# A change to a kernel

A Trainium2 kernel in raw Bass. Each change is traced through the code before it is run; then its result is given, and at the end why.

## The inputs

The reference program's inputs, by name, type and shape:

~~~text
x: float32 [8, 512, 256]
ctx_768: float32 [8, 64, 192]
L0_xattn_ln1_w: float32 [256]
L0_xattn_ln1_b: float32 [256]
L0_xattn_ln2_w: float32 [192]
L0_xattn_ln2_b: float32 [192]
L0_xattn_ln3_w: float32 [256]
L0_xattn_ln3_b: float32 [256]
L0_xattn_Wq: float32 [256, 256]
L0_xattn_Wkv: float32 [192, 512]
L0_xattn_Wproj: float32 [256, 256]
L0_xattn_bproj: float32 [256]
L0_xattn_W1: float32 [256, 1024]
L0_xattn_b1: float32 [1024]
L0_xattn_W2: float32 [1024, 256]
L0_xattn_b2: float32 [256]
L1_xattn_Wq1: float32 [256, 1024]
L1_xattn_Wk1: float32 [256, 1024]
L1_xattn_Wv1: float32 [256, 1024]
L1_xattn_Wo1: float32 [1024, 256]
L1_xattn_bo1: float32 [256]
L1_xattn_Wq2: float32 [256, 1024]
L1_xattn_Wk2: float32 [192, 1024]
L1_xattn_Wv2: float32 [192, 1024]
L1_xattn_Wo2: float32 [1024, 256]
L1_xattn_bo2: float32 [256]
L1_xattn_Wp: float32 [256, 2048]
L1_xattn_bp: float32 [2048]
L1_xattn_Wf: float32 [1024, 256]
L1_xattn_bf: float32 [256]
L1_xattn_g1: float32 [256]
L1_xattn_b1: float32 [256]
L1_xattn_g2: float32 [256]
L1_xattn_b2: float32 [256]
L1_xattn_g3: float32 [256]
L1_xattn_b3: float32 [256]
~~~

## The kernel

This version passes the check below. Parts that the changes do not touch are left out, as marked.

~~~python
import numpy as np
import concourse.bass as bass
from concourse import mybir
from concourse.alu_op_type import AluOpType as ALU
from contextlib import ExitStack
from functools import partial
FP = mybir.dt.float32
FR = mybir.dt.float32r
ACT = mybir.ActivationFunctionType
AX = mybir.AxisListType
NB, NT, C, CC, NK, FF = 8, 512, 256, 192, 64, 1024
EPS = 1e-5
P_LN1W, P_LN1B, P_LN2W, P_LN2B, P_LN3W, P_LN3B = 0, 2, 4, 6, 8, 10
# ... lines 14 to 30 left out
class Line:
    def __init__(self, eng, sem):
        self.eng, self.sem, self.count, self.items, self.seen = eng, sem, 0, [], {}
    def wait(self, *marks):
        for m in marks:
            if m is None:
                continue
            sem, n = m
            if self.seen.get(sem.name, 0) >= n:
                continue
            self.seen[sem.name] = n
            self.items.append((0, self.eng.wait_ge, (sem, n), {}))
    def quiet(self, f, *a, **k):
        self.items.append((0, f, a, k))
    def do(self, f, *a, **k):
        self.items.append((1, f, a, k))
        self.count += 1
        return (self.sem, self.count)
# ... lines 49 to 55 left out
class Port:
    def __init__(self, sem):
        self.sem, self.count = sem, 0
    def start(self, line, out, in_):
        line.items.append((16, line.eng.dma_start, (out, in_), {}))
        line.items[-1] = (0, start_dma, (line.eng, out, in_, self.sem), {})
        self.count += 16
        return (self.sem, self.count)
def start_dma(eng, out, in_, sem):
    eng.dma_start(out, in_).then_inc(sem, 16)
def build(nc, x, ctx_in, par, con, bias, wts, out):
    es = ExitStack()
    with es:
        R = es.enter_context(nc.sbuf_tensor("R", [128, NR], FR))
        F = es.enter_context(nc.sbuf_tensor("F", [128, NF], FP))
        PS = es.enter_context(nc.psum_tensor("PS", [128, 4096], FP))
        xs = nc.dram_tensor("xs", [NB, NT, C], FP, kind="Internal").ap()
# ... lines 73 to 75 left out
        pe = Line(nc.tensor, sem("pe_done"))
        act = Line(nc.scalar, sem("act_done"))
        dve = Line(nc.vector, sem("dve_done"))
# ... lines 79 to 113 left out
        free = [[] for _ in range(8)]
        def barrier():
            marks = [ln.last() for ln in (pe, act, dve, pool)] + [(p.sem, p.count) for p in ports if p.count]
            for ln in lines:
                ln.wait(*marks)
# ... lines 119 to 126 left out
            one(o, L[0], Rr[1], False, False, share=share)
            return one(o, L[1], Rr[0], False, stop, mark, share=share)
        def rnd(line, o, i):
            if line is act:
                return act.do(nc.scalar.activation, o, i, ACT.Identity)
            if line is dve:
                return dve.do(nc.vector.tensor_copy, o, i)
            return pool.do(nc.gpsimd.tensor_scalar, o, i, 1.0, 1.0, ALU.mult, ALU.mult)
        def rest(line, o, i, hi):
            return line.do(line.eng.tensor_tensor, o, i, f32(hi), ALU.subtract)
        ident = fa.take(128)
        prm = fa.take(NPAR)
        ve = fa.take(4)
        rstd = fa.take(4)
        mhalf = fa.take(4)
        stt = fa.take(4, 6)
        mv = fa.take(4, 2)
        X = [fa.take(4, C) for _ in range(2)]
        brow = fa.take(C)
        xt = fa.take(4, C)
        xf = xt.rearrange("p a b -> p (a b)").rearrange("p (a b) -> p a b", a=2)
        ns = [pair(2, NT) for _ in range(2)]
        slot = [ra.take(4096) for _ in range(3)]
        slot_read = [None] * 4
        c_in = pt_c.start(sp, ident, con[:, K_ID:K_ID + 128])
        c_in = pt_c.start(sp, prm, par)
        k_mh = pool.do(nc.gpsimd.memset, mhalf, -0.5)
        def view(t, b):
            return t[b].rearrange("(p q) c -> p q c", p=128)
        x_ready = {}
        x_free = [None] * 4
        sto = [None] * 4
        stored = {}
        def load_x(b, src):
            sp.wait(x_free[b % len(X)], sto[b % len(X)], stored.get(b))
            x_ready[b] = pt_x[b % len(X)].start(sp, X[b % len(X)], view(src, b))
# ... lines 163 to 169 stand in the diff
            for q in range(4):
                m = dve.do(nc.vector.bn_stats, stt[:, q, :], src[:, q, 0:n])
            dve.wait(m)
            for q in range(4):
                m = dve.do(nc.vector.bn_aggr, mv[:, q, :], stt[:, q, :])
            dve.wait(m)
            m = dve.do(nc.vector.tensor_scalar, ve, mv[:, :, 1], EPS, None, ALU.add)
            pool.wait(m, k_mh)
            m = pool.do(nc.gpsimd.tensor_tensor, rstd, ve, mhalf, ALU.pow)
            dve.wait(m)
            for q in range(4):
                m = dve.do(nc.vector.tensor_scalar, xt[:, q, 0:n], src[:, q, 0:n], mv[:, q, 0:1],
                           rstd[:, q:q + 1], ALU.subtract, ALU.mult)
# ... lines 183 to 190 stand in the diff
                pe.wait(ready, *free[b0 + k])
                for q in range(4):
                    f = pe.do if q == 3 else pe.quiet
                    m = f(nc.tensor.transpose, bank(b0 + k)[:, 128 * q:128 * q + 128],
                          xt[:, q, 128 * k:128 * k + 128], ident)
            act.wait(m)
            for k in range(2):
                ln["b"] = act.do(nc.scalar.activation, xf[:, k, :], bank(b0 + k), ACT.Identity,
                                 scale=prm[:, wcol + k:wcol + k + 1], bias=prm[:, bcol + k:bcol + k + 1])
# ... lines 200 to 209 stand in the diff
        def take_bias(i):
            sp.wait(ln["bias"])
            b_in[0] = pt_b.start(sp, brow, bias[i].partition_broadcast(128))
        w = {}
        def place(key):
            at = {"w1": 1, "w2": 2, "q1": 0, "k1": 3, "v1": 1, "o1": 2, "q2": 3, "k2": 0, "v2": 1, "o2": 2, "f": 1}
            if key == "p":
                return shaped(slot[0], 0, (2, 2 * FF)), shaped(slot[3], 0, (2, 2 * FF)), (0, 3)
            if key in at:
                i, off, n = at[key], 0, 2048
                dims = (8, C) if key in ("w2", "o1", "o2", "f") else (2, 1024)
            else:
                i = 0
                off, n, dims = {"kv": (0, 1024, (2, 512)), "q": (2048, 512, (2, C)), "proj": (3072, 512, (2, C))}[key]
            return shaped(slot[i], off, dims), shaped(slot[i], off + n, dims), (i,)
        def split(key):
            return place(key)[0:2]
        def fetch(keys, stage, used):
            n_st = stage.shape[1] // 512
            jobs, loaded = [], {}
            marks = {key: {} for key in keys}
            for key in keys:
                hi, lo, slots = place(key)
                src = wts[key]
                rows, cols = src.shape
                for k in range((rows + 127) // 128):
                    n = min(128, rows - 128 * k)
                    for c0 in range(0, cols, 512):
                        c1 = min(cols, c0 + 512)
                        st = stage[0:n, 512 * (len(jobs) % n_st):512 * (len(jobs) % n_st) + c1 - c0]
                        jobs.append((key, hi[0:n, k, c0:c1], lo[0:n, k, c0:c1],
                                     src[128 * k:128 * k + n, c0:c1], st, slots))
            def load(i):
                if i < len(jobs):
                    sp.wait(*used[i % n_st])
                    loaded[i] = pt_w[i % n_st].start(sp, jobs[i][4], jobs[i][3])
# ... lines 246 to 248 left out
            def step(i):
                key, hi, lo, _, st, slots = jobs[i]
                dve.wait(loaded[i], *[slot_read[j] for j in slots])
                h = rnd(dve, hi, st)
                eng = pool if i % 3 == 0 else dve
                eng.wait(h)
                m = rest(eng, lo, st, hi)
                used[i % n_st] = [m]
                marks[key][eng is pool] = m
# ... lines 258 to 260 left out
        def run(steps):
            while steps:
                steps.pop(0)()
        first_n = {}
        def opening(bi, wcol, bcol, b0):
            def rows():
                take_bias(bi)
                load_x(0, xs)
            def norm_a():
                ln_a(0)
            def norm_b():
                ln_b(b0, wcol, bcol, ln["a"])
                first_n[0] = ln_c(0)
            return [rows, norm_a, norm_b]
        def o_proj(W, wk, slots, ready, b, last, dst, b0=6):
            for half in range(2):
                m = o_half(W, wk, slots, ready, b, half, b0 + half)
            if last:
                store_x(b, dst, x_ready[b])
                x_free[b % len(X)] = x_ready[b]
            return m
        def o_half(W, wk, slots, ready, b, half, bk):
# ... lines 283 to 288 left out
            xv = X[b % len(X)][:, 2 * half:2 * half + 2, :]
            dve.wait(m, x_ready[b])
            x_ready[b] = dve.do(nc.vector.tensor_tensor, xv,
                                bank(bk).rearrange("p (a c) -> p a c", a=2), xv, ALU.add)
            free[bk] = [x_ready[b]]
            return m
        def phase1():
            Wq, Wk, Wp = split("q"), split("kv"), split("proj")
            sel = ra.take(4, 128)
            yd = pair(2, NB, 2, NK)
            X.extend(fa.take(4, C) for _ in range(2))
# ... lines 300 to 304 left out
            self_ = X[2][:, 0:2, :].rearrange("p a b -> p (a b)").rearrange("p (a b) -> p a b", a=4)
            pst = [stage[:, 1024 * i:1024 * i + 1024] for i in range(2)]
            SQ = [fa.take(32) for _ in range(2)]
            SR = [fa.take(32) for _ in range(2)]
            M = fa.take(4, 128)
            OFs, SF, RS = [fa.take(NT) for _ in range(2)], fa.take(NT), fa.take(NT)
            q_s = [pair(NT) for _ in range(3)]
            k_s = [pair(512) for _ in range(3)]
            v_s = [pair(4, 128) for _ in range(3)]
# ... lines 314 to 316 left out
            o_s = [pair(NT) for _ in range(4)]
# ... lines 318 to 321 left out
            cx = X[1][:, :, 0:CC]
            cin = pt_x[1].start(sp, cx, ctx_in.rearrange("b s c -> (b s) c").rearrange("(q p) c -> p q c", p=128))
            load_x(0, x)
            run(fetch(("kv", "q", "proj"), stage, [[] for _ in range(4)]))
            dve.wait(m)
            for v in v_s:
                rnd(dve, v[0][:, :, 64:128], m2f)
                dve.do(nc.vector.memset, f32(v[1])[:, :, 64:128], 0.0)
            c_ready = rnd(dve, sel, self_)
# ... lines 331 to 339 left out
            for k, n in ((0, 128), (1, 64)):
                m = act.do(nc.scalar.activation, xf[0:n, k, :], bank(k)[0:n, :], ACT.Identity,
                           scale=prm[0:n, P_LN2W + k:P_LN2W + k + 1], bias=prm[0:n, P_LN2B + k:P_LN2B + k + 1])
                dve.wait(m)
                h = rnd(dve, yn[0][0:n, k, :], xf[0:n, k, :])
                dve.wait(h)
                l = rest(dve, yn[1][0:n, k, :], xf[0:n, k, :], yn[0][0:n, k, :])
                dve.wait(l)
                for part in range(2):
                    for d in range(2):
                        y = dve.do(nc.vector.tensor_copy, yd[part][0:n, k, :, d, :],
                                   f32(yn[part])[0:n, k, :].rearrange("p (b s) -> p b s", b=NB))
            ln["xt_free"] = [l]
            x_free[1] = a
            x_free[2] = c_ready
            for g in range(2):
# ... lines 356 to 360 left out
                h = rnd(act, KT[0][:, g, :], bank(2 + g))
                dve.wait(h)
                kt_ready = rest(dve, KT[1][:, g, :], bank(2 + g), KT[0][:, g, :])
            ln_a(0)
            ln_b(6, P_LN1W, P_LN1B, ln["a"])
            n_ready = {0: ln_c(0)}
            for i in range(6):
                free[i] = [act.last()]
            NU = 2 * NB
            q_rdy, k_rdy, v_rdy, nm_rdy, o_rdy = {}, {}, {}, {}, {}
# ... lines 371 to 376 left out
            def A(w_, bk):
                b, g = divmod(w_, 2)
                s = w_ % 3
                pe.wait(n_ready[b], *w["q"], *free[bk])
# ... lines 381 to 383 left out
                if g == 1:
                    n_free[b % 2] = m
                act.wait(m, c_done.get(w_ - 3))
                h = rnd(act, q_s[s][0], bank(bk))
                dve.wait(h)
                q_rdy[w_] = rest(dve, q_s[s][1], bank(bk), q_s[s][0])
# ... lines 390 to 398 left out
            def V(b, bk):
# ... lines 400 to 404 left out
                h = rnd(act, VF[0], bank(bk)[:, 0:256])
                dve.wait(h)
                vf["rdy"] = rest(dve, VF[1], bank(bk)[:, 0:256], VF[0])
# ... lines 408 to 416 left out
            def B(u, q, bk):
# ... lines 418 to 421 left out
                r = dve.do(nc.vector.tensor_reduce, M[:, q, 0:8], bank(bk).rearrange("p (a b) -> p a b", a=8),
                           AX.X, ALU.max)
# ... lines 424 to 450 left out
            def Ph(t, j, e):
                pool.wait(e, d_done.get((t - 1, j)))
                return rnd(pool, both(P[0], j), pst[j])
            def Pl(t, j, h):
                dve.wait(h)
                p_rdy[t, j] = st_free[j] = rest(dve, both(P[1], j), pst[j], both(P[0], j))
            def D(d, j):
                s, k, bk = d % 3, d % 2, 4 + j
                pe.wait(p_rdy[d, j], v_rdy[d], *free[bk])
                for i in range(2):
                    pp = 2 * j + i
                    m = mm3(bank(bk), [v[:, pp, :] for v in v_s[s]], [v[:, pp, :] for v in P], i == 0, i == 1,
                            mark=(i == 1))
                d_done[d, j] = d_done[d] = m
                half = slice(64 * j, 64 * j + 64)
                act.wait(m, norm.get(("m1", d - 1)))
                e1 = act.do(nc.scalar.activation, SF[half, :], bank(bk)[64:128, :], ACT.Identity)
                act.wait(o_rdy.get(d - 2))
                e2 = act.do(nc.scalar.activation, OFs[k][half, :], bank(bk)[0:64, :], ACT.Identity)
                free[bk] = [e2]
                norm["e2", d] = e2
                if j == 1:
                    sp.wait(e1, norm.get(("r", d - 2)))
                    norm["m1", d] = pt_1[k].start(sp, SQ[k], SF[0:128:16, :])
            def N1(d):
                k = d % 2
                dve.wait(norm["m1", d], norm.get(("m2", d - 2)))
                m = dve.do(nc.vector.reciprocal, SR[k], SQ[k])
                norm["r", d] = m
                sp.wait(m)
                norm["m2", d] = m2_ = pt_2[k].start(sp, sd[k].rearrange("(p k) -> p k", k=32), SR[k])
                sp.wait(m2_, norm.get(("mul", d - 1)))
                norm["m3", d] = pt_3[k].start(sp, RS, sd[k].rearrange("(h n) -> h n", h=8).unsqueeze(1)
                                              .to_broadcast([8, 16, NT]))
            def N2(d):
                s, k = d % 4, d % 2
                dve.wait(norm["m3", d], norm["e2", d])
                m = dve.do(nc.vector.tensor_tensor, OFs[k], OFs[k], RS, ALU.mult)
                norm["mul", d] = m
                pool.wait(m, e_done.get(d - 4))
                h = rnd(pool, o_s[s][0], OFs[k])
                pool.wait(h)
                o_rdy[d] = rest(pool, o_s[s][1], OFs[k], o_s[s][0])
            ok = lambda v: 0 <= v < NU
            st_free, e_done = [None, None], {}
            ahead = fetch(("w1", "w2"), fa.take(512), [[]])
            for s in range(-2, NU + 4):
# ... lines 498 to 503 stand in the diff
                    Pl(d, 1, late)
                    D(d, 0)
                if ok(t):
                    h0 = Ph(t, 0, ex)
                if ok(w_):
                    A(w_, 2)
                if ok(u):
                    B(u, 0, 6)
                    B(u, 1, 7)
                    if u % 2 == 0:
                        V(u // 2, 3)
                if ok(d - 1):
                    N1(d - 1)
# ... lines 517 to 549 stand in the diff
        def mlp(gated, wcol, bcol, names, src, dst):
            W1, W2 = split(names[0]), split(names[1])
            hf = [fa.take(NT) for _ in range(3)]
# ... lines 553 to 558 stand in the diff
            h_rdy, o_done, hfree, gfree = {}, {}, {}, {}
            per = 2 if gated else 1
            nb = {"n": 0}
            def up(n):
                b, m_ = divmod(n, 8)
                pe.wait(n_ready[b], *w[names[0]])
                bks = []
                for g in range(per):
                    bk = nb["n"] % 4
                    nb["n"] += 1
                    bks.append(bk)
                    c0 = FF * g + 128 * m_
                    pe.wait(*free[bk])
                    for k in range(2):
                        m = mm3(bank(bk), [v[:, k, c0:c0 + 128] for v in W1], [v[:, k, :] for v in ns[b % 2]],
                                k == 0, k == 1, mark=(k == 1))
                slot_read[1] = m
                if m_ == 7:
                    n_free[b % 2] = m
                s = n % 3
                if gated:
                    act.wait(m, gfree.get(n - 3))
                    g = act.do(nc.scalar.activation, gf[s], bank(bks[1]), ACT.Gelu,
                               bias=prm[:, P_FBP + 8 + m_:P_FBP + 9 + m_])
                    dve.wait(g, hfree.get(n - 3))
                    h = dve.do(nc.vector.scalar_tensor_tensor, out=hf[s], in0=bank(bks[0]),
                               scalar=prm[:, P_FBP + m_:P_FBP + m_ + 1], in1=gf[s], op0=ALU.add, op1=ALU.mult)
                    gfree[n] = h
                    free[bks[0]], free[bks[1]] = [h], [g]
                else:
                    act.wait(m, hfree.get(n - 3))
                    h = act.do(nc.scalar.activation, hf[s], bank(bks[0]), ACT.Gelu,
                               bias=prm[:, P_FB1 + m_:P_FB1 + m_ + 1])
                    free[bks[0]] = [h]
                pool.wait(h, o_done.get(n - 4))
                hh = rnd(pool, hs[n % 4][0], hf[s])
                dve.wait(hh)
                h_rdy[n] = hfree[n] = rest(dve, hs[n % 4][1], hf[s], hs[n % 4][0])
            def down(n):
                b, m_ = divmod(n, 8)
                o0 = 4 + 2 * (b % 2)
                pe.wait(h_rdy[n], *w[names[1]])
                if m_ == 0:
                    pe.wait(*free[o0], *free[o0 + 1])
                for q in range(4):
                    o = bank(o0 + q // 2)[:, 256 * (q % 2):256 * (q % 2) + 256]
                    lhs = [v[:, 128 * q:128 * q + 128] for v in hs[n % 4]]
                    m = mm3(o, lhs, [v[:, m_, :] for v in W2], m_ == 0 and q % 2 == 0, m_ == 7,
                            mark=(q == 3), share=True)
                o_done[n] = slot_read[2] = m
                if m_ == 7:
                    dve.wait(m, x_ready[b])
                    for i in range(2):
                        xv = X[b % len(X)][:, 2 * i:2 * i + 2, :]
                        r = dve.do(nc.vector.tensor_tensor, xv,
                                   bank(o0 + i).rearrange("p (a c) -> p a c", a=2), xv, ALU.add)
                        free[o0 + i] = [r]
                    x_free[b % len(X)] = r
                    store_x(b, dst, r)
            for n in range(N + 2):
                if n < N:
# ... lines 620 to 634 stand in the diff
                    at[n]()
                if n > 40 and len(ahead) > 4:
                    ahead.pop(0)()
            run(ahead)
        def phase3():
            Wq, Wk, Wv, Wo = split("q1"), split("k1"), split("v1"), split("o1")
            ka, kb, qa, qb = [[[ra.take(NT) for _ in range(2)] for _ in range(2)] for _ in range(4)]
            v_s = [pair(4, 2, 192) for _ in range(2)]
            P = pair(4, 2 * NT)
            o_s = [pair(NT) for _ in range(2)]
            wk = fa.take(6 * 512)
            pst = [wk[:, 1024 * i:1024 * i + 1024] for i in range(2)]
            OA, OB = wk[:, 2048:2560], wk[:, 2560:3072]
            RS = fa.take(NT)
            M = fa.take(4, 128)
            SQ, SR = [fa.take(8) for _ in range(2)], [fa.take(8) for _ in range(2)]
            top, low = slice(0, 64), slice(64, 128)
            z = pool.do(nc.gpsimd.memset, M, 0.0)
            for i in range(2):
                pool.do(nc.gpsimd.memset, f32(v_s[i][0][:, :, :, 64:128]), 1.0)
                v0 = pool.do(nc.gpsimd.memset, f32(v_s[i][1][:, :, :, 64:128]), 0.0)
            k0 = {}
            def clear(i):
                for h in range(2):
                    dve.do(nc.vector.memset, f32(qb[i][h])[low, :], 0.0)
                    m = dve.do(nc.vector.memset, f32(kb[i][h])[low, :], 0.0)
                dve.wait(m)
# ... lines 662 to 667 stand in the diff
            q_rdy, k_rdy, v_rdy, nm_rdy, o_rdy, norm = {}, {}, {}, {}, {}, {}
            c_done, p_rdy, p_free, e_done, ka_rdy = {}, {}, {}, {}, {}
            ex = {"n": 0, "st": [None, None]}
            nmr = {"red": None}
            identity = ACT.Identity
            def QK(u, b0, parts):
                b, p = divmod(u, 8)
                i = u % 2
                pe.wait(n_ready[b], *w["q1"], *w["k1"])
                for n in parts:
                    W = (Wq, Wk)[n]
                    pe.wait(*free[b0 + n])
                    for k in range(2):
                        m = mm3(bank(b0 + n), [v[:, k, 128 * p:128 * p + 128] for v in W],
                                [v[:, k, :] for v in ns[b % 2]], k == 0, k == 1, mark=(k == 1))
                    slot_read[3 * n] = m
                    if n == 0:
                        act.wait(m, c_done.get(u - 2))
                        for h in range(2):
                            src = bank(b0)[64 * h:64 * h + 64, :]
                            hi = act.do(nc.scalar.activation, qa[i][h][top, :], src, identity)
                            q2 = act.do(nc.scalar.activation, qa[i][h][low, :], src, identity)
                            dve.wait(q2)
                            r = dve.do(nc.vector.tensor_tensor, qb[i][h][top, :], src,
                                       f32(qa[i][h])[top, :], ALU.subtract)
                        q_rdy[u] = [q2, r]
                        free[b0] = [q2, r]
                    else:
                        act.wait(m)
                        for h in range(2):
                            src = bank(b0 + 1)[64 * h:64 * h + 64, :]
                            hi = act.do(nc.scalar.activation, ka[i][h][top, :], src, identity)
                            pool.wait(hi)
                            k2 = rnd(pool, kb[i][h][top, :], f32(ka[i][h])[top, :])
                            dve.wait(hi)
                            r = dve.do(nc.vector.tensor_tensor, ka[i][h][low, :], src,
                                       f32(ka[i][h])[top, :], ALU.subtract)
# ... lines 705 to 708 left out
            def V(u, bk):
# ... lines 710 to 713 left out
                pe.wait(n_ready[b], *w["v1"], *free[bk])
# ... lines 715 to 721 left out
                if p == 6 and half == 1:
                    n_free[b % 2] = m
# ... lines 724 to 729 left out
                for e in range(2):
                    r = rest(dve, v_s[s][1][:, 2 * half:2 * half + 2, :, 128 * e:128 * e + 64],
# ... lines 732 to 735 left out
            def B(u, q, b0):
# ... lines 737 to 741 left out
                r = dve.do(nc.vector.tensor_reduce, M[:, q, 0:128:64], bank(b0, 2).rearrange("p (a b) -> p a b", a=2),
                           AX.X, ALU.max)
# ... lines 744 to 775 left out
            def Pj(t, j, n, e):
                pool.wait(e, p_free.get((t - 1, j)))
                return rnd(pool, P[0][:, j, :], pst[n])
            def Pl(t, j, n, h):
                dve.wait(h)
                l = rest(dve, P[1][:, j, :], pst[n], P[0][:, j, :])
                p_rdy[t, j] = l
                ex["st"][n] = l
            def D(d, j):
                s = (d // 2) % 2
                i = d % 2
                pe.wait(p_rdy[d, j], v_rdy[d // 2, j // 2])
                if j == 0:
                    pe.wait(*free[4], *free[5])
                vh, vl = v_s[s]
                for h in range(2):
                    cs = slice(64 * h, 64 * h + 128)
                    ph, pl = [v[:, j, NT * h:NT * h + NT] for v in P]
                    m = mm3(bank(4 + h), (vh[:, j, i, cs], vl[:, j, i, cs]), (ph, pl), j == 0, j == 3,
                            mark=(h == 1))
                p_free[d, j] = m
                if j == 3:
                    k = d % 2
                    act.wait(m, norm.get(("m1", d - 1)), *w["o1"])
                    act.do(nc.scalar.activation, OB[64:65, :], bank(4)[64:65, :], identity)
                    e1 = act.do(nc.scalar.activation, OB[0:1, :], bank(5)[0:1, :], identity)
                    act.wait(o_rdy.get(d - 1))
                    act.do(nc.scalar.activation, OA[0:64, :], bank(4)[0:64, :], identity)
                    e2 = act.do(nc.scalar.activation, OA[64:128, :], bank(5)[64:128, :], identity)
                    free[4] = free[5] = [e2]
                    sp.wait(e1, norm.get(("r", d - 2)))
                    pt_1[k].start(sp, SQ[k][0:64, :], OB[64:65, :])
                    norm["m1", d] = pt_1[k].start(sp, SQ[k][64:128, :], OB[0:1, :])
                    norm["e2"] = e2
            def N1(d):
                k = d % 2
                dve.wait(norm["m1", d], norm.get(("m2", d - 2)))
                m = dve.do(nc.vector.reciprocal, SR[k], SQ[k])
                norm["r", d] = m
                sp.wait(m)
                dr = sd[k]
                m2 = pt_2[k].start(sp, dr[0:1024].rearrange("(p k) -> p k", k=8), SR[k])
                norm["m2", d] = m2
                sp.wait(m2, norm.get(("mul", d - 1)))
                for h in range(2):
                    m3 = pt_3[k].start(sp, RS[64 * h:64 * h + 64, :],
                                       dr[512 * h:512 * h + 512].partition_broadcast(64))
                norm["m3", d] = m3
            def N2(d):
                s = d % 2
                pool.wait(norm["m3", d], norm["e2"])
                m = pool.do(nc.gpsimd.tensor_tensor, OA, OA, RS, ALU.mult)
                norm["mul", d] = m
                pool.wait(m, e_done.get(d - 2))
                h = rnd(pool, o_s[s][0], OA)
                pool.wait(h)
                o_rdy[d] = rest(pool, o_s[s][1], OA, o_s[s][0])
            def E(e, half, bk):
                b, p = divmod(e, 8)
                e_done[e] = e_done[e - 1] = o_half(Wo, p - 1, o_s, [o_rdy[e], *w["o1"]], b, half, bk)
                if p == 7 and half == 1:
                    store_x(b, xs, x_ready[b])
                    x_free[b % len(X)] = x_ready[b]
            ok = lambda v: 0 <= v < NU
            late = []
            for s in range(-1, NU + 4):
                t, u, d = s, s + 1, s - 1
                b, p = divmod(max(t, 0), 8)
                for j in range(4):
                    if ok(t):
                        C1(t, j)
                    if ok(u) and j == 0:
# ... lines 848 to 863 stand in the diff
                        late.append((t, j, n, Pj(t, j, n, ex_m)))
                    e = s - 2 if j == 3 else s - 3
                    if j % 2 == 1 and 0 <= e < NU and e % 2 == 1:
                        E(e, int(j == 1), 2 if j == 3 else 7)
                    if ok(u) and j == 3:
                        NM(u, 6)
                    if ok(u) and j in (1, 2):
                        B(u, 2 * j - 2, 2)
                    if ok(d - 1) and j == 0:
                        N1(d - 1)
                    if ok(d - 1) and j == 2:
                        N2(d - 1)
                    if s == 0 and ahead:
                        ahead.pop(0)()
                        ahead.pop(0)()
                    if s == NU - 1 and j == 0:
                        ahead = opening(3, P_G2, P_B2, 6)
                        ahead[1:1] = [*fetch(("k2", "q2", "v2"), xt.rearrange("p a b -> p (a b)"),
                                             [list(ln["xt_free"]) for _ in range(2)]), context]
                    elif s >= NU - 1 and ahead:
                        ahead.pop(0)()
                    if j == 2 and p == 6 and t >= 0 and b + 1 < NB:
                        ln_b(6, P_G1, P_B1, ln["a"])
                        n_ready[b + 1] = ln_c(b + 1)
                if t >= 0 and b + 1 < NB:
                    if p == 3:
                        load_x(b + 1, xs)
                    if p == 4:
                        ln_a(b + 1)
            run(ahead)
        def context():
            cx = xt[:, :, 0:CC]
            sp.wait(*[m for key in ("k2", "q2", "v2") for m in w[key]])
            cin = pt_c.start(sp, cx, ctx_in.rearrange("b s c -> (b s) c").rearrange("(q p) c -> p q c", p=128))
            for k, n in ((0, 128), (1, 64)):
                pe.wait(cin, *free[6 + k])
                for q in range(4):
# ... lines 901 to 903 left out
                act.wait(m, n_free[1])
                h = rnd(act, ns[1][0][0:n, k, :], bank(6 + k)[0:n, :])
                dve.wait(h)
                l = rest(dve, ns[1][1][0:n, k, :], bank(6 + k)[0:n, :], ns[1][0][0:n, k, :])
                free[6 + k] = [l]
            ln["xt_free"] = [m]
        def phase4():
            Wq, Wk, Wv, Wo = split("q2"), split("k2"), split("v2"), split("o2")
            cd = pair(2, NB, 2, NK)
            m4 = ra.take(2, 128)
            sel = ra.take(2, 128)
            X.append(fa.take(4, C))
# ... lines 916 to 923 left out
            SQ, SR = [fa.take(16) for _ in range(2)], [fa.take(16) for _ in range(2)]
            q_s = [pair(2, NT) for _ in range(2)]
            k_s = [pair(2, 128) for _ in range(3)]
            v_s = [pair(2, 128) for _ in range(4)]
            nm_s = ra.take(NT)
            P = pair(2, NT)
            o_s = [[pair(NT) for _ in range(2)] for _ in range(2)]
            pt_c.start(sp, M[:, 0:2, :], con[:, K_M4:K_M4 + 256].rearrange("p (a b) -> p a b", a=2))
            m = pt_c.start(sp, M[:, 2:4, :], con[:, K_S4:K_S4 + 256].rearrange("p (a b) -> p a b", a=2))
            wst, wst_used = fa.take(2048), [[] for _ in range(4)]
            ahead = fetch(("o2",), wst, wst_used)
            ahead.pop(0)()
            dve.wait(m)
            rnd(dve, m4, M[:, 0:2, :])
            c_ready = rnd(dve, sel, M[:, 2:4, :])
            dve.wait(c_ready)
            z = dve.do(nc.vector.memset, M, 0.0)
            for k, n in ((0, 128), (1, 64)):
                for part in range(2):
                    for dd in range(2):
                        y = dve.do(nc.vector.tensor_copy, cd[part][0:n, k, :, dd, :],
                                   f32(cT[part])[0:n, k, :].rearrange("p (b s) -> p b s", b=NB))
            n_free[1] = y
            n_ready = dict(first_n)
            NU = 4 * NB
            q_rdy, k_rdy, v_rdy, nm_rdy, o_rdy, norm = {}, {}, {}, {}, {}, {}
            c_done, d_done, e_done = {}, {}, {}
# ... lines 951 to 954 left out
            def A(w_, i, bk):
# ... lines 956 to 958 left out
                pe.wait(n_ready[b], *w["q2"], *free[bk])
# ... lines 960 to 963 left out
                h = rnd(act, q_s[s][0][:, i, :], bank(bk))
                dve.wait(h)
                q_rdy[w_] = rest(dve, q_s[s][1][:, i, :], bank(bk), q_s[s][0][:, i, :])
                slot_read[3] = m
                free[bk] = [q_rdy[w_]]
                if v4 == 3 and i == 1:
                    n_free[b % 2] = m
# ... lines 971 to 1000 left out
            def B(u, i):
# ... lines 1002 to 1007 left out
                r = dve.do(nc.vector.tensor_reduce, M[:, :, 64 * i:64 * i + 64:32],
                           bank(bk).rearrange("p (q h k) -> p q h k", q=4, h=2), AX.X, ALU.max)
# ... lines 1010 to 1032 left out
            def Ph(t, e):
                pool.wait(e, d_done.get(t - 1))
                return rnd(pool, fl(P[0]), pst[0])
            def Pl(t, h):
                dve.wait(h)
                pf["p"] = p_rdy[t] = rest(dve, fl(P[1]), pst[0], fl(P[0]))
            def D(d):
                s, k = d % 4, d % 2
                pe.wait(p_rdy[d], v_rdy[d], *free[4])
                for i in range(2):
                    one(bank(4), m4[:, i, :], P[0][:, i, :], i == 0, False)
                    ms = one(bank(4), m4[:, i, :], P[1][:, i, :], False, i == 1, mark=(i == 1))
                act.wait(ms, norm.get(("m1", d - 1)))
                e1 = act.do(nc.scalar.activation, SF, bank(4), ACT.Identity)
                free[4] = [e1]
                sp.wait(e1, norm.get(("r", d - 2)))
                norm["m1", d] = pt_1[k].start(sp, SQ[k], SF[0:128:32, :])
                for i in range(2):
                    pe.wait(*free[2 + i])
                    m = mm3(bank(2 + i), [v[:, i, :] for v in v_s[s]], [v[:, i, :] for v in P], True, True, mark=True)
                    act.wait(m, o_rdy.get(d - 2))
                    e2 = act.do(nc.scalar.activation, OFs[k][:, i, :], bank(2 + i), ACT.Identity)
                    free[2 + i] = [e2]
                norm["e2", d] = e2
                d_done[d] = m
# ... lines 1058 to 1067 left out
                for h in range(4):
                    m3_ = pt_3[k].start(sp, RS[64 * (h % 2):64 * (h % 2) + 64, h // 2, :],
                                        dr[512 * h:512 * h + 512].partition_broadcast(64))
                norm["m3", d] = m3_
            def N2(d):
                k = d % 2
                dve.wait(norm["m3", d], norm["e2", d])
                m = dve.do(nc.vector.tensor_tensor, fl(OFs[k]), fl(OFs[k]), fl(RS), ALU.mult)
                norm["mul", d] = m
                pool.wait(m, e_done.get(d - 2))
                hs_ = [rnd(pool, o_s[k][i][0], OFs[k][:, i, :]) for i in range(2)]
                pool.wait(hs_[1])
                for i in range(2):
                    o_rdy[d] = rest(pool, o_s[k][i][1], OFs[k][:, i, :], o_s[k][i][0])
            def E(e, half):
                b, p = divmod(e, 4)
                e_done[e] = o_half(Wo, 2 * p, o_s[e % 2], [o_rdy[e], *w["o2"]], b, half, 6)
                if p == 3 and half == 1:
                    store_x(b, xs, x_ready[b])
                    x_free[b % len(X)] = x_ready[b]
            ok = lambda v: 0 <= v < NU
            for s in range(-2, NU + 4):
                t, u, w_, d, e = s, s + 1, s + 2, s - 1, s - 3
                nb_ = w_ // 4 + 1
                if ok(t):
                    ec = Cc(t)
                if ok(w_):
                    A(w_, 0, 5)
                if ok(d):
                    D(d)
                if ok(t):
                    ph = Ph(t, ec)
                if ok(u):
                    B(u, 0)
                    B(u, 1)
                if ok(w_):
                    A(w_, 1, 5)
                if ok(t):
                    Pl(t, ph)
                if ok(w_) and w_ % 4 == 3 and nb_ < NB:
                    ln_b(6, P_G2, P_B2, ln["a"])
                    n_ready[nb_] = ln_c(nb_)
                if ok(d - 1):
                    N2(d - 1)
                if ok(d):
                    N1(d)
                if ok(e):
                    E(e, 0)
                if ok(w_):
                    KV(w_)
                if ok(u):
                    NM(u, 5)
                if ok(e):
                    E(e, 1)
                if ok(w_) and w_ % 4 == 2 and nb_ < NB:
                    ln_a(nb_)
                if ok(w_) and w_ % 4 == 1 and nb_ < NB:
                    load_x(nb_, xs)
                if w_ == NU:
                    ahead = opening(4, P_G3, P_B3, 6)
                    ahead[1:1] = fetch(("p", "f"), wst, wst_used)
                for _ in range(4):
                    if ahead and s >= 0:
                        ahead.pop(0)()
            run(ahead)
        def phase(k, words, f, *a):
            total = NALL - (4096 if k > 1 else 0)
            with nc.sbuf_tensor(f"R{k}", [128, words], FR) as r, nc.sbuf_tensor(f"F{k}", [128, total - words], FP) as g:
                ra.a, ra.at, ra.size = r, 0, words
                fa.a, fa.at, fa.size = g, 0, total - words
                f(*a)
            barrier()
            del X[2:]
        phase(1, 25088, phase1)
        slot.append(shaped(es.enter_context(nc.sbuf_tensor("W3", [128, 4096], FR)), 0, (4096,)))
        phase(2, 14000, mlp, False, P_LN3W, P_LN3B, ("w1", "w2"), xs, xs)
        phase(3, 24700, phase3)
        phase(4, 20000, phase4)
        phase(5, 14000, mlp, True, P_G3, P_B3, ("p", "f"), xs, out)
        block = es.enter_context(nc.Block())
        @block.sync
        def _(e):
            sp.play()
        @block.tensor
        def _(e):
            pe.play()
        @block.scalar
        def _(e):
            act.play()
        @block.vector
        def _(e):
            dve.play()
        @block.gpsimd
        def _(e):
            pool.play()
NR, NF, NALL = 16384, 3552, 33224
_W = {"kv": "L0_xattn_Wkv", "q": "L0_xattn_Wq", "proj": "L0_xattn_Wproj", "w1": "L0_xattn_W1",
# ... lines 1165 to 1176 left out
def kernel(**inputs):
# ... lines 1178 to 1181 left out
    arrays = {"x": np.ascontiguousarray(a["x"]), "ctx": np.ascontiguousarray(a["ctx_768"]),
              "par": np.ascontiguousarray(np.concatenate([_columns(a[k]) for k in _COLS], axis=1)),
              "con": constants(),
              "bias": np.ascontiguousarray(np.stack([a[k] for k in _ROWS]))}
# ... lines 1186 to 1189 left out
    out = nc.dram_tensor("out_0", (NB, NT, C), FP, kind="ExternalOutput").ap()
    build(nc, t["x"], t["ctx"], t["par"], t["con"], t["bias"], {k: t["w_" + k] for k in _W}, out)
    r = _run(nc, [{"in_" + k: v for k, v in arrays.items()}], core_ids=[0])
    return r.results[0]["out_0"]
~~~

## The check

Each version is built for the chip and then run in the instruction-level simulator with its race detector on. The run must end, and the outputs must be finite and agree with the reference within bounds. A version can fail by a data race, a semaphore race, a deadlock, NaN or inf, wrong values, a read of memory that it has not written, or a refusal by the build. The simulator fills memory that was never written with NaN and refuses most reads of bytes that still belong to an earlier tile. The race detector takes semaphore waits and drains, with what follows from them, as order. Queue order serves between TensorE's matmuls and transposes, except in the row-tile case below; on another engine it does not order a compute instruction's write after an earlier compute instruction's read, whatever the distance. It also counts as data races, when nothing orders them, two engines on one PSUM bank and 32-partition quadrant, reads included; two matmuls from different row tiles of one tiling mode into one bank and quadrant; and two Pool instructions in which different Q7 cores both read or both write the same 16 partitions, the cores being counted from each operand's start partition. A wait on an engine's compute instruction covers its earlier compute instructions. Most reads of SBUF or PSUM bytes last written under another tensor's name are refused, padding included.

## Change 1, to the kernel above

~~~diff
--- before.py
+++ after.py
@@ -163,7 +163,7 @@
         def store_x(b, dst, done):
             sp.wait(done)
             stored[b] = sto[b % len(X)] = pt_o[b % len(X)].start(sp, view(dst, b), X[b % len(X)])
-        ln = {"xt_free": [], "bias": None}
+        ln = {"xt_free": [], "bias": None, "by": pool}
         n_free = [None, None]
         def stats(src, n, ready):
             dve.wait(ready, *ln["xt_free"], c_in)
@@ -183,8 +183,9 @@
             return m
         def ln_a(b):
             ln["a"] = stats(X[b % len(X)], C, x_ready[b])
-            pool.wait(ln["a"], b_in[0])
-            ln["bias"] = x_ready[b] = pool.do(nc.gpsimd.tensor_tensor, X[b % len(X)], X[b % len(X)],
+            by = ln["by"]
+            by.wait(ln["a"], b_in[0])
+            ln["bias"] = x_ready[b] = by.do(by.eng.tensor_tensor, X[b % len(X)], X[b % len(X)],
                                               brow.unsqueeze(1).to_broadcast([128, 4, C]), ALU.add)
         def ln_b(b0, wcol, bcol, ready):
             for k in range(2):
@@ -200,10 +201,11 @@
                 free[b0 + k] = [ln["b"]]
         def ln_c(b):
             nh, nl = ns[b % 2]
-            pool.wait(ln["b"], n_free[b % 2])
-            m = rnd(pool, nh, xf)
-            pool.wait(m)
-            m = rest(pool, nl, xf, nh)
+            by = ln["by"]
+            by.wait(ln["b"], n_free[b % 2])
+            m = rnd(by, nh, xf)
+            by.wait(m)
+            m = rest(by, nl, xf, nh)
             ln["xt_free"] = [m]
             return m
         b_in = [None]
@@ -498,6 +500,8 @@
                 t, u, w_, d, e = s, s + 1, s + 2, s - 1, s - 3
                 nb_ = w_ // 2 + 1
                 norm_next = ok(w_) and w_ % 2 == 1 and nb_ < NB
+                if norm_next:
+                    ln_a(nb_)
                 if ok(t):
                     ex = Cc(t, 0)
                 if ok(d):
@@ -517,33 +521,31 @@
                 if ok(t):
                     ex = Cc(t, 1)
                     Pl(t, 0, h0)
+                if norm_next:
+                    ln_b(2, P_LN1W, P_LN1B, ln["a"])
+                    n_ready[nb_] = ln_c(nb_)
                 if ok(w_):
                     K(w_)
-                if norm_next:
-                    ln_a(nb_)
                 if ok(u):
                     B(u, 2, 6)
                     B(u, 3, 7)
                 if ok(d - 1):
                     N2(d - 1)
+                if ok(e) and e % 2 == 1:
+                    e_done[e] = e_done[e - 1] = o_proj(Wp, 0, [o_s[(e - 1) % 4], o_s[e % 4]], [o_rdy[e], *w["proj"]],
+                                                       e // 2, True, xs, 2)
+                if ok(w_) and w_ % 2 == 0 and nb_ < NB:
+                    load_x(nb_, x)
                 if ok(d):
                     D(d, 1)
                 if ok(t):
                     late = Ph(t, 1, ex)
                 if ok(u):
                     NM(u, 3)
-                if norm_next:
-                    ln_b(6, P_LN1W, P_LN1B, ln["a"])
-                    n_ready[nb_] = ln_c(nb_)
-                if ok(u):
                     VM(u)
-                if ok(e) and e % 2 == 1:
-                    e_done[e] = e_done[e - 1] = o_proj(Wp, 0, [o_s[(e - 1) % 4], o_s[e % 4]], [o_rdy[e], *w["proj"]],
-                                                       e // 2, True, xs, 2)
-                if ok(w_) and w_ % 2 == 0 and nb_ < NB:
-                    load_x(nb_, x)
-                if s > 0 and ahead:
-                    ahead.pop(0)()
+                for _ in range(1 if s < 12 else 2):
+                    if s > 0 and ahead:
+                        ahead.pop(0)()
                 if s == NU - 3:
                     ahead += opening(1, P_LN3W, P_LN3B, 6)
             run(ahead)
@@ -553,6 +555,7 @@
             gf = [fa.take(NT) for _ in range(3)] if gated else None
             hs = [pair(NT) for _ in range(4)]
             n_ready = dict(first_n)
+            ln["by"] = dve
             ahead = [] if gated else fetch(("q1", "k1", "v1"), fa.take(1024), [[], []])
             at = {} if gated else dict(zip((57, 59, 61), opening(2, P_G1, P_B1, 4)))
             N = 8 * NB
@@ -620,15 +623,16 @@
                     up(n)
                     b, m_ = divmod(n, 8)
                     if b + 1 < NB:
-                        if m_ == 2:
+                        if m_ == 1:
                             load_x(b + 1, src)
-                        if m_ == 4:
+                        if m_ == 3:
                             ln_a(b + 1)
                         if m_ == 6:
+                            n_ready[b + 1] = ln_c(b + 1)
+                        if m_ == 5:
                             k = nb["n"] % 4
                             b0 = k if k < 3 else 0
                             ln_b(b0, wcol, bcol, ln["a"])
-                            n_ready[b + 1] = ln_c(b + 1)
                 if n >= 2:
                     down(n - 2)
                 if n in at:
@@ -662,6 +666,7 @@
                 for h in range(2):
                     k0[i] = dve.do(nc.vector.memset, f32(kb[i][h])[64:65, :], 1.0)
             n_ready = dict(first_n)
+            ln["by"] = pool
             ahead = fetch(("o1",), wk[:, 2048:3072], [[], []])
             ahead.pop(0)()
             NU = 8 * NB
@@ -848,16 +853,20 @@
                         QK(u, 2, (0,))
                     if ok(t):
                         n, ex_m = C2(t, j)
-                    if late:
+                    if late and j == 0:
                         Pl(*late.pop())
-                    if ok(d) and j < 2:
+                    if ok(d) and j == 0:
                         D(d, j)
                     if ok(u) and j == 0:
                         QK(u, 2, (1,))
                     if ok(u) and j == 1:
                         V(u, 6)
+                    if ok(d) and j == 1:
+                        D(d, j)
                     if ok(u) and j >= 2:
                         B(u, 2 * j - 3, 6)
+                    if late:
+                        Pl(*late.pop())
                     if ok(d) and j >= 2:
                         D(d, j)
                     if ok(t):
~~~

### Trace

1. The hunks in order.
   - `ln` gains `"by": pool`.
   - `ln_a` runs the in-place bias add on X through `ln["by"]`. `ln_c` runs the rounding and remainder into `ns[b % 2]` through it.
   - Phase 1: `ln_a(nb_)` moves to the top of the step. `ln_b`/`ln_c` move before `K(w_)` and go from banks 6,7 to 2,3. `o_proj` and `load_x` move before `D(d, 1)`. `ahead` pops twice per step from s = 12.
   - `mlp` sets `ln["by"] = dve`.
   - `mlp` loop: `load_x` moves from m_ 2 to 1, `ln_a` from 4 to 3, `ln_b` from 6 to 5, and `ln_c` stays at 6, now apart from `ln_b`.
   - Phase 3 sets `ln["by"] = pool`. At j ≥ 1 `Pl` moves later in the slot, and `D(d, 1)` moves behind `V(u, 6)`.

2. Are the operands of `ln_a` and `ln_c` legal on the Vector engine, and is same-engine order kept? `by.eng.tensor_tensor` takes X and a broadcast `brow`, all SBUF tensors from partition 0. `rnd(dve, ...)` becomes `tensor_copy` and `rest(dve, ...)` becomes `tensor_tensor`, both already used that way for `yn`. The Trainium skill's Vector-engine page says the pipeline drain does not make a same-engine read after write safe. `by.wait(ln["a"], b_in[0])` stands before the add, and `by.wait(m)` stands between `rnd` and `rest`. With `by = dve` these become real waits on `dve_done`, so both pairs are ordered.

3. Phase 1 loads against residuals. `load_x(nb_, x)` runs at w_ = 2(nb_-1), so s = 2·nb_ - 4. Its slot was last used by batch nb_-4, whose `o_proj` runs at e = 2(nb_-4)+1, so s = e+3 = 2·nb_ - 4, the same step. For nb_ = 4 both fall at s = 4. The new text keeps `o_proj` above `load_x`, so `x_free[0]` and `sto[0]` are fresh when `sp.wait(x_free..., sto..., stored...)` is emitted. For nb_ = 1, s = -2: `x_free[1] = a` was set earlier. The order survives the move.

4. Phase 1 normalisation. At s = -1 (w_ = 1), `ln_a(1)` uses the `x_ready[1]` emitted at s = -2. `xt` is guarded by `ln["xt_free"]`. `ln_c(nb_)` waits `n_free[nb_ % 2]`: the printed A for batch nb_-2, g = 1, ran at w_ = 2·nb_-3, two steps before w_ = 2·nb_-1. The last case is w_ = 13, s = 11, nb_ = 7. Closed on the printed lines.

5. Could banks 2,3 clash under `ln_b(2, ...)`? `pe.wait(ready, *free[b0 + k])` precedes the transposes, and `free[b0 + k] = [ln["b"]]` follows the ACT reads. `A(w_, 2)` waits `*free[bk]`. The bodies of `V`, `NM` and `o_half` that would show their waits are left out. `o_proj` already shared banks 2 and 3 with them through `free`, but their waits are not visible here. No fault is visible.

6. The faster `ahead` in phase 1. "w1" and "w2" give 4 + 8 = 12 jobs, and opening's steps are appended at s = 13. `load_x(0, xs)` then uses slot 0, last used by batch 4, whose e = 9 ran at s = 12 and set `x_free[0]` and `sto[0]`. `ln_c(0)` waits `n_free[0]` from batch 6, whose A ran at s = 11. No `norm_next` remains after s = 11, so `xt` is not contended. This holds.

7. The `mlp` loop. After phase 1 `del X[2:]` leaves len(X) = 2, and the printed lines of `mlp` append nothing, so slot = b % 2. The loop emits `up(n)`, then the `load_x` branch, then `if n >= 2: down(n - 2)`. The last `down` of batch b-1 is index 8(b-1)+7 = 8b-1, emitted at n = 8b+1, which is m_ = 1 of batch b. Does `load_x(b + 1)` at m_ = 1 come after it?
   - n = 1 (b = 0): `load_x(1)` goes to X[1]. Phase 1's barrier covers earlier users, so nothing is wrong.
   - n = 9 (b = 1, m_ = 1): `load_x(2, src)` goes to X[0]. It emits `sp.wait(x_free[0], sto[0], stored.get(2))`. Only afterwards does `down(7)` run, with b = 0, m_ = 7.
   - `down(7)` does `dve.wait(m, x_ready[0])`, adds banks 4 and 5 into `X[0]`, and only then sets `x_free[b % len(X)] = r` and calls `store_x(0, ...)`.
   - At m_ = 2 (n = 10) `down(7)` had been emitted one iteration earlier, so its marks were the ones waited for.

8. Can another wait close that gap? At n = 9 in phase 2, `x_free[0]`, `sto[0]` and `stored[2]` are all phase 1 marks, met before the barrier's end. The SP queue holds nothing else that waits on `down(7)`: `ahead.pop(0)()` needs n > 40 and `at` starts at 57. The earlier SP entry is `load_x(1)`, which waits only on old marks. The dve side waits on PE's m and `x_ready[0]`, the bias add of batch 0; neither covers the load of batch 2. So the DMA write into X[0] and the Vector read and write of X[0] have no order in either direction. The SP can issue the load near the start of phase 2, long before the residual add.

9. The same holds for a middle and the last trip. n = 33 (b = 4): `load_x(5)` into X[1] precedes `down(31)` of batch 3; `x_free[1]` then holds batch 1's residual. n = 49 (b = 6): `load_x(7)` into X[1] precedes `down(47)` of batch 5. Phase 5 repeats it. Besides the race, the residual of batch b-1 would be added to batch b+1's row data, so values would also go wrong.

10. The split of `ln_b` (m_ 5) and `ln_c` (m_ 6): within one n, `ln_c` stands above `ln_b`, but m_ takes one value per n, so `ln_b` at 8b+5 precedes `ln_c` at 8b+6. `ln_c` waits `ln["b"]` and `n_free`, set by batch b-1's `up` at m_ = 7. `up` of batch b+1 comes at 8b+8, after `n_ready[b + 1]`. Nothing wrong there.

11. Phase 3: `late` is emptied at j = 0 before `D(d, 0)`, so `p_rdy[d, 3]` exists before `D(d, 3)`. For j ≥ 1 `Pl(t, j-1)` follows `Pj(t, j-1)`, which waited `p_free[t-1, j-1]`. `D(d, 1)` still precedes `Pj(t, 1)`. The bodies of `V` and `C2` are left out in part. No fault shows.

12. Weighing: every wait names a mark already emitted, so no deadlock is expected. Step 7 gives an unordered SBUF overlap that exists whatever the timing. Wrong values follow from the same overlap, but the race detector should name the unordered pair on X[0] first. The forecast is a data race in phase 2.

Verdict before the run: it fails with a data race (chance of passing: 3 in 100).

### Result

The version failed with a data race.

~~~text
RaceCondition: Single-core race (core 0)
READ(F) without proper synchronization with prior op WRITE(F) that updates x_in0 to 64, but this READ only waited on x_in0 >= 48. The prior op is SDMA packets on HWDGE queue of SP (qSPDynamicHW) engines 0,1,2,3,4,5,6,7,8,9,10,11,12,13,14,15 (#92 on engine 0).
Prior Instruction I-239 :  SP DMACopy out=[dt.float32@F_set+220:[[3552, 128], [1, 1024]]] in=[dt.float32@xs_set+262144:[[1024, 128], [1, 1024]]] queue=qSPDynamicHW mode=Copy oob_is_err=True cce_op=AluOpType.bypass single_packet=False ant_dge_precooked=True  update:S[x_in0]+=16
Current Instruction I-19874 : DVE TensorTensor wait:S[pe_done]>=242 out=[dt.float32@F_set+220:[[3552, 128], [1, 512]]] in=[dt.float32@PS_set+2048:[[4096, 128], [1, 512]], dt.float32@F_set+220:[[3552, 128], [1, 512]]] op=AluOpType.add  update:S[dve_done]++1
~~~

## Trying a fix

Step 7 found this. I-239 is `load_x(2, src)` at n = 9, reading xs+262144 (batch 2) into X[0] and raising x_in0 to 64. I-19874 is `down(7)`'s residual add, which waited only for 48. The load must be emitted after `down(7)`, hence at m_ == 2.

~~~diff
--- before.py
+++ after.py
@@ -624,5 +624,5 @@
                     b, m_ = divmod(n, 8)
                     if b + 1 < NB:
-                        if m_ == 1:
+                        if m_ == 2:
                             load_x(b + 1, src)
                         if m_ == 3:
~~~

`down(8b - 1)` is emitted at n = 8b + 1, so a load at n = 8b + 2 waits for the new `x_free` and `sto`, in phases 2 and 5 alike. `ln_a` at m_ == 3 still follows the load, and `ln_b` and `ln_c` keep their new places. Every wait names an earlier mark, so no deadlock is expected. The main risk is a second race in the moved steps of phase 1 or 3, whose bodies are partly left out. Chance of passing: 88 in 100.

The patched version passed the check.

The run confirms that the load at m_ == 2 clears the reported race and that no second fault shows in the simulator; the patched version was not run on a chip. The patch cures the fault in phases 2 and 5 through their shared line. It gives up only the earlier load, which now stands one iteration before `ln_a` instead of two. The "hence at m_ == 2" above is stricter than the code: m_ == 2 is the first trip on which the load's present place, above the `down` call, follows `down(8b - 1)`, but a load at m_ == 1 placed below that call would be emitted after it too (not run). No other hunk was tested alone.

## Why change 1 failed

The deciding rule comes from the code: `sp.wait` takes the marks stored when `load_x` is emitted, so a `down` emitted later adds nothing to it. Before the change, the load's place at m_ == 2 put it behind the residual add and store of the buffer's last user. A chip would be harmed too: the Trainium skill's architecture page calls unsynced concurrent access to the same memory a real hazard. Not run on a chip.

The trace in hindsight. Step 7 decided it by asking at n = 9 whether `load_x(2, src)` follows `down(7)`; step 8 then ruled out other waits. The recount agrees with steps 7 and 9: `down(8b-1)` runs at n = 8b+1, and the trips at n = 33 and n = 49 pair batches 5 with 3 and 7 with 5. Steps 5 and 11 rested partly on left-out lines; the patched version keeps those phase 1 and phase 3 moves and passes, which settles them for the simulator only. It also keeps the split of `ln_b` and `ln_c` that step 10 cleared.

To carry over. When a prefetch into a rotating buffer is moved earlier in an unrolled pipeline, compute the trip and the place in it where the buffer's previous user is emitted, and check that the marks the prefetch waits for, as they stand when it is emitted, cover that user.
